# A change to a kernel

A Trainium2 kernel in Tile for eight cores. Each change is traced through the code before it is run; then its result is given, and at the end why.

## The inputs

From the reference program:

~~~python
kernel_name = 'mk_adaln_d1_jaxref_r4_a8c630'
_drawn_inputs = setup_float32
def setup_float32(seed: int=0):
    np.random.seed(seed)
    _w = jnp.asarray
    def _L0_attn_setup():
        import jax, jax.numpy as jnp
        import numpy as np
        B, S, DIM = (2, 512, 256)
        H, DH = (16, 64)
        WIN = 128
        key = jax.random.key(0)
        k1, k2, k3 = jax.random.split(key, 3)
        x = jax.random.normal(k1, (B, S, DIM), dtype=jnp.float32)
        Wqkv = jax.random.normal(k2, (DIM, 3 * H * DH), dtype=jnp.float32) * DIM ** (-0.5)
        Wout = jax.random.normal(k3, (H * DH, DIM), dtype=jnp.float32) * (H * DH) ** (-0.5)
        return {'x': x, 'Wqkv': Wqkv, 'Wout': Wout}
    _L0_attn_in = _L0_attn_setup()
    def _L0_ffn_setup():
        import math
        import jax, jax.numpy as jnp
        import numpy as np
        B, L, D, FF, E, K = (4, 512, 256, 1024, 8, 2)
        CAPACITY_FACTOR = 1.25
        T = B * L
        CAP = math.ceil(CAPACITY_FACTOR * T * K / E)
        key = jax.random.key(0)
        ks = jax.random.split(key, 7)
        return {'h': jax.random.normal(ks[0], (B, L, D), dtype=jnp.float32), 'gate_w': 0.02 * jax.random.normal(ks[1], (E, D), dtype=jnp.float32), 'gate_b': jnp.zeros((E,), dtype=jnp.float32), 'W1': 0.02 * jax.random.normal(ks[2], (E, D, FF), dtype=jnp.float32), 'b1': jnp.zeros((E, FF), dtype=jnp.float32), 'W2': 0.02 * jax.random.normal(ks[3], (E, FF, D), dtype=jnp.float32), 'b2': jnp.zeros((E, D), dtype=jnp.float32)}
    _L0_ffn_in = _L0_ffn_setup()
    _L0_c = _w((lambda *s: np.random.randn(*s).astype(np.float32) * 0.05)(2, 256))
    _L0_wmod = _w((lambda *s: np.random.randn(*s).astype(np.float32) * 0.05)(256, 6 * 256) * 256 ** (-0.5))
    _d = {'L0_attn_x': _L0_attn_in['x'], 'L0_attn_Wqkv': _L0_attn_in['Wqkv'], 'L0_attn_Wout': _L0_attn_in['Wout'], 'L0_ffn_gate_w': _L0_ffn_in['gate_w'], 'L0_ffn_gate_b': _L0_ffn_in['gate_b'], 'L0_ffn_W1': _L0_ffn_in['W1'], 'L0_ffn_b1': _L0_ffn_in['b1'], 'L0_ffn_W2': _L0_ffn_in['W2'], 'L0_ffn_b2': _L0_ffn_in['b2'], 'L0_c': _L0_c, 'L0_wmod': _L0_wmod}
    _x0 = _d['L0_attn_x']
    _d['L0_attn_x'] = jax.random.normal(jax.random.fold_in(jax.random.key(0), 1), (2, 2048, 256), dtype=_x0.dtype)
    del _x0
    return _d
def setup_float32(seed=0):
    import zlib
    import numpy as np
    out = dict(_drawn_inputs(seed))
    spreads = {'L0_ffn_gate_b': (0.0, 0.8), 'L0_ffn_b1': (0.0, 0.8), 'L0_ffn_b2': (0.0, 0.8)}
    factors = {'L0_ffn_gate_w': 5.811, 'L0_ffn_W1': 7.522, 'L0_ffn_W2': 6.024}
    for name, (base, spread) in spreads.items():
        noise = np.random.default_rng([zlib.crc32(name.encode()), seed]).standard_normal(out[name].shape)
        drawn = base * np.exp(spread * noise) if base else spread * noise
        out[name] = jnp.asarray(drawn.astype(out[name].dtype))
    for name, factor in factors.items():
        out[name] = (out[name] * factor).astype(out[name].dtype)
    return out
def setup_inputs():
    return {k: jnp.asarray(v).astype(jnp.bfloat16) for k, v in setup_float32(0).items()}
~~~

## The kernel

This version passes the check below. Parts that the changes do not touch are left out, as marked.

~~~python
import concourse.bass as bass
import concourse.tile as tile
from concourse import mybir
BF = mybir.dt.bfloat16
HF = mybir.dt.float16
F32 = mybir.dt.float32
U32 = mybir.dt.uint32
I32 = mybir.dt.int32
ACTF = mybir.ActivationFunctionType
ALU = mybir.AluOpType
# ... lines 11 to 16 stand in the diff
        "L0_c": ("core_a", None),
    }
def kernel(tc, ins, outs):
    nc = tc.nc
    x = ins["L0_attn_x"]
    Wqkv, Wout = ins["L0_attn_Wqkv"], ins["L0_attn_Wout"]
# ... lines 23 to 28 left out
    with tc.sbuf_pool(name="const", bufs=1) as cp, tc.sbuf_pool(name="work", bufs=2) as wp, \
            tc.psum_pool(name="ps", bufs=1) as pp:
        bufs = {"s": 3, "a": 4, "acc": 1}
        def psum(tag, shape, dt, name):
            return pp.tile(shape, dt, name=name, tag=tag, bufs=bufs[tag])
# ... lines 34 to 50 left out
        wout_sb = cp.tile([128, 8, 256], BF, name="wout_sb")
# ... lines 52 to 58 left out
        b2n = cp.tile([128, 256], BF, name="b2n")
        nc.gpsimd.memset(b2n[:], 0.0)
        nc.sync.dma_start(out=b2n[0:8, :], in_=b2[:, :])
        w1_sb = cp.tile([128, 8, 2, 1024], BF, name="w1_sb")
        w2_sb = cp.tile([128, 8, 8, 256], BF, name="w2_sb")
# ... lines 64 to 79 left out
        nc.gpsimd.affine_select(out=ident[:], in_=ones_f[:], compare_op=ALU.is_equal, fill=0.0, base=0,
                                pattern=[[-1, 128]], channel_multiplier=1)
        ones_b = cp.tile([128, 128], BF, name="ones_b")
        nc.vector.memset(ones_b[:], 1.0)
        tri_b = cp.tile([128, 128], BF, name="tri_b")
        nc.gpsimd.affine_select(out=tri_b[:], in_=ones_b[:], compare_op=ALU.is_ge, fill=0.0, base=0,
                                pattern=[[1, 128]], channel_multiplier=-1)
        iota8 = cp.tile([128, 8], F32, name="iota8")
# ... lines 88 to 95 stand in the diff
        nc.vector.memset(ptab[:, 0:1], 0.0)
        nc.vector.memset(ptab[:, 4:5], 0.0)
        flag = cp.tile([128, 1], F32, name="flag")
        nc.vector.tensor_copy(flag[:], ptab[:, bass.ds(pid_v, 1)])
        lt_i = cp.tile([128, 8, 8], F32, name="lt_i")
# ... lines 101 to 104 left out
        nc.vector.tensor_copy(ltm[:], lt_i[:].rearrange("p j r -> p (j r)")[:, bass.ds(pid_v * 8, 8)])
        fmask = cp.tile([128, 1], F32, name="fmask")
        nc.vector.tensor_scalar(out=fmask[:], in0=flag[:], scalar1=-1.0, scalar2=1e30, op0=ALU.add, op1=ALU.mult)
        one_c = cp.tile([128, 1], F32, name="one_c")
        nc.vector.memset(one_c[:], 1.0)
        zero8 = cp.tile([128, 8], F32, name="zero8")
# ... lines 111 to 115 left out
        ident_b = cp.tile([128, 128], BF, name="ident_b")
# ... lines 117 to 143 left out
        def gate(g, m):
            shape = list(m.shape)
# ... lines 146 to 157 left out
        h_n = cp.tile([128, 5, 256], HF, name="h_n")
        hT = cp.tile([128, 2, 640], HF, name="hT")
# ... lines 160 to 164 left out
        def ln1(blocks, between=lambda: None):
            n = len(blocks)
            lo, hi = min(blocks), max(blocks) + 1
# ... lines 168 to 182 left out
            nc.scalar.activation(out=h_n[:, last, :], in_=x_sb[:, last, :], func=ACTF.Identity, scale=rs1[:, last - lo:last - lo + 1],
                                 bias=nmr[:, 0:1])
            i0, i1 = lo, hi
            for k in range(2):
# ... lines 187 to 190 left out
                dst, src = hT[:, k, i0 * 128:i1 * 128], tp[:, 0:(i1 - i0) * 128]
# ... lines 192 to 204 left out
        def emit(g, n=1000):
            for _ in range(n):
                if next(g, "end") == "end":
                    return
# ... lines 209 to 213 left out
        v_sb = cp.tile([128, 5, 16, 65], HF, name="v_sb")
# ... lines 215 to 217 left out
        def v_half(j, hf):
            yield "psum"
            ps = psum(side[0], [128, 512], F32, "vps")
# ... lines 221 to 225 left out
            src = ps[:].rearrange("p (h d) -> p h d", d=64)
# ... lines 227 to 235 left out
        def qk_pair(hf, p):
            q0 = 256 * hf
            ps = psum("a", [128, 512], F32, "qps")
# ... lines 239 to 243 left out
            ps = psum("a", [128, 512], F32, "kps")
# ... lines 245 to 249 left out
        def attn_scores(hf, p):
            pss = [psum("s", [128, 512], F32, "sps%d" % h) for h in range(2)]
# ... lines 252 to 260 left out
            for b in range(2):
                sgn = 1 if b == 0 else -1
                nc.gpsimd.affine_select(out=pt[:, :, :, b, :], in_=pt[:, :, :, b, :], compare_op=ALU.is_ge, fill=0.0,
                                        base=(-1 if b == 0 else 0), pattern=[[0, 2], [0, 2], [-sgn, 128]],
                                        channel_multiplier=sgn)
# ... lines 266 to 291 left out
        def sums_in_range(hf):
            rec = rec_all[:, hf].rearrange("p a b c -> p (a b c)")
            cl = wp.tile([128, 32], F32, name="cl", bufs=1)
            nc.vector.tensor_scalar(out=cl[:], in0=rec, scalar1=1.0 / 32768.0, scalar2=64.0, op0=ALU.max, op1=ALU.min)
            yield
            eq = wp.tile([128, 32], F32, name="eq", bufs=1)
            nc.vector.tensor_tensor(out=eq[:], in0=cl[:], in1=rec, op=ALU.is_equal)
            yield "psum"
            ps = psum("a", [1, 32], F32, "okp")
            nc.tensor.matmul(ps[:], lhsT=one_c[:], rhs=eq[:], start=True, stop=True)
            yield
            ok = wp.tile([1, 1], I32, name="ok")
            nc.vector.tensor_reduce(out=ok[:], in_=ps[:], op=ALU.min, axis=AX.X)
            yield
            oks[hf] = nc.values_load_multi_w_load_instructions(ok[0:1, 0:1], min_val=0, max_val=128,
                                                               skip_runtime_bounds_check_because="a count of 128 rows")[1][0]
        def attend_safe(hf, acc):
# ... lines 309 to 319 left out
            with tc.For_i(0, 8) as p:
# ... lines 321 to 324 left out
                for i in range(2):
# ... lines 326 to 335 left out
                    for base, sgn in ((-1, 1), (128, -1)):
                        nc.gpsimd.affine_select(out=s3, in_=s3, compare_op=ALU.is_ge, fill=-1e30, base=base,
                                                pattern=[[0, 2], [sgn, 256]], channel_multiplier=-sgn)
# ... lines 339 to 362 left out
        b1f = cp.tile([128, 8, 8], F32, name="b1f")
# ... lines 364 to 387 left out
        def prep_gb():
            yield "psum"
            gp = psum(side[0], [128, 512], F32, "gp")
            mod_rows(gp, 0, 5)
            yield
            yield from gate(gb_b[:], gp[:, 0:256])
        def prep_gate():
# ... lines 395 to 398 left out
            ps = psum(side[0], [128, 256], BF, "gwp")
# ... lines 400 to 423 left out
        h2b = cp.tile([128, 4, 256], BF, name="h2b")
        lg = cp.tile([128, 4, 8], F32, name="lg")
        def post(hf, acc):
# ... lines 427 to 463 left out
        def modulate(i, on_dve):
            hm_ = wp.tile([128, 256], F32, name="hmod", bufs=2)
            if on_dve:
                nc.vector.scalar_tensor_tensor(out=hm_[:], in0=x1[:, i, :], scalar=mv2[:, i, 0:1], in1=cbR[:], op0=ALU.subtract, op1=ALU.mult)
                yield
                nc.vector.scalar_tensor_tensor(out=h2b[:, i, :], in0=hm_[:], scalar=rs2[:, i:i + 1], in1=sbR[:], op0=ALU.mult, op1=ALU.add)
            else:
                nc.scalar.activation(out=hm_[:], in_=x1[:, i, :], func=ACTF.Identity, scale=rs2[:, i:i + 1], bias=mb2[:, i:i + 1])
                yield
                nc.gpsimd.tensor_tensor(out=hm_[:], in0=hm_[:], in1=cbR[:], op=ALU.mult)
                yield
                nc.gpsimd.tensor_tensor(out=h2b[:, i, :], in0=hm_[:], in1=sbR[:], op=ALU.add)
            yield
        m8 = cp.tile([128, 4, 8], F32, name="m8")
        ix = cp.tile([128, 4, 8], U32, name="ix")
        oh = cp.tile([128, 4, 3, 8], BF, name="oh")
        slot = cp.tile([128, 4, 2], F32, name="slot")
# ... lines 481 to 486 stand in the diff
            bl = slice(2 * hf, 2 * hf + 2)
            for i in range(2 * hf, 2 * hf + 2):
                nc.vector.max(out=m8[:, i, :], in_=lg[:, i, :])
            yield
            for i in range(2 * hf, 2 * hf + 2):
                nc.vector.max_index(out=ix[:, i, :], in_max=m8[:, i, :], in_values=lg[:, i, :])
            yield
            nc.vector.tensor_tensor(out=oh[:, bl, 0:2, :], in0=ix[:, bl, 0:2].unsqueeze(3).to_broadcast([128, 2, 2, 8]),
                                    in1=iota8[:].unsqueeze(1).unsqueeze(1).to_broadcast([128, 2, 2, 8]), op=ALU.is_equal)
            yield
            nc.vector.tensor_tensor(out=oh[:, bl, 2, :], in0=oh[:, bl, 0, :], in1=oh[:, bl, 1, :], op=ALU.add)
            yield "psum"
            ps = psum("a", [128, 512], F32, "cps")
            f = lambda i: oh[:, 2 * hf + i].rearrange("p c e -> p (c e)")
            nc.tensor.matmul(ps[:, 48:72], lhsT=ones_b[:], rhs=f(0), start=True, stop=False)
            nc.tensor.matmul(ps[:, 48:72], lhsT=ones_b[:], rhs=f(1), start=False, stop=True)
            nc.tensor.matmul(ps[:, 0:24], lhsT=tri_b[:], rhs=f(0), start=True, stop=True)
            nc.tensor.matmul(ps[:, 24:48], lhsT=ones_b[:], rhs=f(0), start=True, stop=False)
            nc.tensor.matmul(ps[:, 24:48], lhsT=tri_b[:], rhs=f(1), start=False, stop=True)
            yield
            cc = cc_[hf]
# ... lines 508 to 524 stand in the diff
            yield
            sl2 = wp.tile([128, 2, 2, 8], F32, name="sl2")
            nc.vector.tensor_tensor(out=sl2[:], in0=sl[:].unsqueeze(2).to_broadcast([128, 2, 2, 8]), in1=oh[:, bl, 0:2, :], op=ALU.mult)
            yield
            nc.vector.tensor_reduce(out=slot[:, bl, :], in_=sl2[:], op=ALU.add, axis=AX.X)
            yield
        def probs():
            ex = wp.tile([128, 4, 8], F32, name="ex", bufs=1)
            nc.vector.tensor_tensor(out=ex[:], in0=m8[:], in1=m8[:, :, 0:1].to_broadcast([128, 4, 8]), op=ALU.subtract)
            yield
            nc.scalar.activation(out=ex[:], in_=ex[:], func=ACTF.Exp)
            yield
            yield
            se = wp.tile([128, 4, 1], F32, name="se", bufs=1)
            nc.vector.tensor_reduce(out=se[:], in_=ex[:], op=ALU.add, axis=AX.X)
            yield
            nc.vector.reciprocal(out=se[:], in_=se[:])
            yield
            nc.vector.tensor_tensor(out=prb[:], in0=ex[:, :, 0:2], in1=se[:].to_broadcast([128, 4, 2]), op=ALU.mult)
            yield
        ybT = [cp.tile([128, 2, 768], BF, name="ybT%d" % h) for h in range(2)]
        ytiles = []
        engs = {"pe": (nc.tensor, ENG.PE), "act": (nc.scalar, ENG.Activation), "dve": (nc.vector, ENG.DVE)}
        one_i = cp.tile([1, 2], I32, name="one_i")
        nc.vector.memset(one_i[:], 1)
        nc.vector.memset(one_i[:, 1:2], 256)
        why = "constants, or counts and bases of 256 tokens"
        consts = {key: nc.values_load_multi_w_load_instructions(one_i[0:1, :], engines=[et], min_val=1, max_val=256,
                                                                skip_runtime_bounds_check_because=why)[1]
                  for key, (_, et) in engs.items()}
        def y_psum(tag):
# ... lines 556 to 563 stand in the diff
            if waiting and not psum_ok:
                return
            waiting.clear()
            while chain:
                try:
                    if next(chain[0]):
                        waiting.append(1)
# ... lines 571 to 678 stand in the diff
            cnt2 = cp.tile([128, 16], F32, name="cnt2")
            nc.vector.tensor_tensor(out=cnt2[:], in0=cc_[0][:, 2, 0:16], in1=cc_[1][:, 2, 0:16], op=ALU.add)
            with tc.collective(replica_groups=[list(range(8))], shared_outs=[every[:]], sems=1) as cc:
                (recv,) = cc.sems
                inc = cc.remote_dma_broadcast_einops(every[:], cnt2[:], remote_sem=recv, repeat="R p f -> S p R f")
                cc.wait_inc(recv, inc, acquire=[every[:]])
            yield
        def keep_weights():
            base = cp.tile([128, 16], F32, name="base")
            ev2 = cp.tile([128, 16, 8], F32, name="ev2")
            nc.vector.tensor_tensor(out=ev2[:], in0=every[:].rearrange("p r f -> p f r"),
                                    in1=ltm[:].unsqueeze(1).to_broadcast([128, 16, 8]), op=ALU.mult)
# ... lines 691 to 694 left out
            nc.vector.tensor_tensor(out=base1[:], in0=base[:], in1=cc_[0][:, 2, 0:16], op=ALU.add)
            pos = cp.tile([128, 4, 16], F32, name="pos")
            for hf, b in ((0, base), (1, base1)):
                nc.vector.tensor_tensor(out=pos[:, 2 * hf:2 * hf + 2, :], in0=cc_[hf][:, 0:2, 0:16],
                                        in1=b[:].unsqueeze(1).to_broadcast([128, 2, 16]), op=ALU.add)
                yield
            nc.vector.scalar_tensor_tensor(out=pos[:], in0=pos[:], scalar=CAP, in1=oh[:, :, 0:2, :].rearrange("p i c e -> p i (c e)"),
                                           op0=ALU.is_le, op1=ALU.mult)
            yield
            nc.vector.tensor_reduce(out=cw[:], in_=pos[:].rearrange("p i (c e) -> p i c e", c=2), op=ALU.add, axis=AX.X)
            yield
# ... lines 706 to 712 stand in the diff
            ohs_ = late["ohs"]
            for i in range(2):
                for ch in range(2):
                    nc.gpsimd.tensor_scalar(out=ohs_[:, hf, i, ch, :], in0=iotaS[:], scalar1=slot[:, 2 * hf + i, ch:ch + 1], scalar2=None,
                                            op0=ALU.is_equal)
                    yield
        def diagonals(hf):
            if hf == 0:
                late["diag"] = wp.tile([128, 4, 2, 128], BF, name="diag", tag="ohw", bufs=1)
            diag = late["diag"]
            for i in range(2):
                for ch in range(2):
                    b = 2 * hf + i
                    nc.vector.tensor_scalar(out=diag[:, b, ch, :], in0=ident_b[:], scalar1=cw[:, b, ch:ch + 1], scalar2=None, op0=ALU.mult)
                yield
        def weights(hf):
            ohs_, diag = late["ohs"], late["diag"]
            for j in range(2):
                wps = psum("a", [128, 2, 256], F32, "wps")
                for s in range(2):
                    for i in range(2):
                        for ch in range(2):
                            q = 2 * j + s
                            nc.tensor.matmul(wps[:, s, i * 128:(i + 1) * 128], lhsT=ohs_[:, hf, i, ch, q * 128:(q + 1) * 128],
                                             rhs=diag[:, 2 * hf + i, ch, :], start=(ch == 0), stop=(ch == 1))
                    yield
# ... lines 739 to 744 stand in the diff
                yt = psum("a", [128, 2, 256], BF, "ytp")
                for s in range(2):
                    for k in range(2):
                        q = 2 * j + s
                        nc.tensor.transpose(yt[:, s, k * 128:(k + 1) * 128], ybT[hf][:, k, q * 128:(q + 1) * 128], ident_b[:])
                yield
                nc.vector.tensor_tensor(out=yb[:, 2 * j:2 * j + 2, :], in0=yt[:], in1=gb_b[:].unsqueeze(1).to_broadcast([128, 2, 256]), op=ALU.mult)
                yield
            yield
            for i in range(2):
                ps = psum("a", [128, 256], F32, "fps")
                for s in range(4):
                    nc.tensor.matmul(ps[:], lhsT=ohT[hf][:, s, i * 128:(i + 1) * 128], rhs=yb[:, s, :], start=(s == 0), stop=(s == 3))
# ... lines 758 to 763 stand in the diff
            fin = cp.tile([128, 2, 8, 256], BF, name="fin%d" % hf, tag="wqkv_sb" if hf == 0 else "kq")
            with tc.collective(replica_groups=[list(range(8))], shared_outs=[fin[:, 0], fin[:, 1]], sems=2) as cc:
                for w in work:
                    emit(w)
                incs = [cc.remote_dma_broadcast_einops(fin[:, i], res[hf][:, i, :], remote_sem=cc.sems[i], repeat="R p f -> S p R f")
                        for i in range(2)]
                for i in range(2):
                    cc.wait_inc(cc.sems[i], incs[i], acquire=[fin[:, i]])
            for i in range(2):
                nc.sync.dma_start(out=of[:, :, 2 * hf + i, :], in_=fin[:, i])
        for j in (1, 2, 0):
            for h in range(2):
                emit(v_half(j, h))
        seq = [(hf, p) for hf in range(2) for p in range(8)]
        pts, os_, oTs, accs = {}, {}, {}, {}
        N = len(seq)
        def at(t, n, mid=lambda: None):
            ns = [n] * 4 if isinstance(n, int) else list(n)
            def rest(psum_ok=False):
                for _ in range(ns.pop(0)):
                    fill(psum_ok or t >= 9 or side[0] == "acc")
            def project(u):
                hf, p = seq[u]
                if p == 0:
                    accs[hf] = psum("acc", [128, 2, 256], F32, "acc")
                attn_proj(p, oTs.pop(u), accs[hf])
            if t + 1 < N:
                qk_pair(*seq[t + 1])
                if t == 11:
                    while chain:
                        fill()
                    project(7)
                    with tc.If(oks[0] < 128, preferred_fallthrough_block=True):
                        attend_safe(0, accs[0])
                    chain.extend([post(0, accs[0]), routing(0)])
                rest(True)
            if t - 2 in pts:
                os_[t - 2] = attn_av(*seq[t - 2], pts.pop(t - 2))
                rest()
            if t < N:
                pts[t] = attn_scores(*seq[t])
                rest()
            mid()
            if t - 3 in os_:
                oTs[t - 3] = attn_tr(*seq[t - 3], os_.pop(t - 3))
# ... lines 809 to 815 stand in the diff
        for t in range(9):
            if t == 4:
                side[0] = "a"
            at(t, 1 if t < 6 else 2)
            if 2 <= t:
                nc.gpsimd.tensor_tensor(out=woutg[:, t - 2, :], in0=wout_sb[:, t - 2, :], in1=ga_b[:], op=ALU.mult)
        nc.gpsimd.tensor_tensor(out=woutg[:, 7, :], in0=wout_sb[:, 7, :], in1=ga_b[:], op=ALU.mult)
        while chain:
            fill()
        chain.append(sums_in_range(0))
        at(9, (0, 0, 0, 1))
        at(10, (1, 1, 1, 0))
        at(11, (2, 0, 1, 3))
        m0, m1 = modulate(0, False), modulate(1, True)
        at(12, (1, 1, 0, 2))
        emit(m1, 1)
        at(13, (2, 1, 1, 1), lambda: emit(m0, 2))
        at(14, (1, 1, 1, 1), lambda: emit(m0))
        at(15, (0, 0, 0), lambda: (emit(m1), ex.load(0), ex.pick(0), ex.pick(1)))
        while chain:
            fill()
        ex.gather(0)
        y_psum("a")
        at(16, 0)
        ex.pick(2)
# ... lines 841 to 881 stand in the diff
~~~

## The check

Each version is built for the chip and then run in the instruction-level simulator with its race detector on. The run must end, and the outputs must be finite and agree with the reference within bounds. A version can fail by a data race, a semaphore race, a deadlock, NaN or inf, wrong values, a read of memory that it has not written, or a refusal by the build. The simulator fills memory that was never written with NaN and refuses most reads of bytes that still belong to an earlier tile. Tile gives a tile its slot at its first write; tiles of one tag take their slots in the order in which the code first writes them, while other ready work may be reordered; a deadlock over slots is found when the kernel is built.

## Change 1, to the kernel above

~~~diff
--- before.py
+++ after.py
@@ -11,6 +11,7 @@
 AX = mybir.AxisListType
 ENG = mybir.EngineType
 CAP = 640.0
+E0 = 4
 def input_shard_spec():
     return {
         "L0_attn_x": ("core_a", None, None),
@@ -88,8 +89,8 @@
         nc.gpsimd.iota(iota8[:], pattern=[[1, 8]], base=0, channel_multiplier=0, allow_small_or_imprecise_dtypes=True)
         iotaS = cp.tile([128, 512], HF, name="iotaS")
         nc.gpsimd.iota(iotaS[:], pattern=[[1, 512]], base=1, channel_multiplier=0, allow_small_or_imprecise_dtypes=True)
-        iota1 = cp.tile([128, 256], HF, name="iota1")
-        nc.gpsimd.iota(iota1[:], pattern=[[1, 256]], base=1, channel_multiplier=0, allow_small_or_imprecise_dtypes=True)
+        iota1 = cp.tile([128, 512], HF, name="iota1")
+        nc.gpsimd.iota(iota1[:], pattern=[[1, 512]], base=1, channel_multiplier=0, allow_small_or_imprecise_dtypes=True)
         nc.gpsimd.memset(b1n[64:128, :], 0.0)
         ptab = cp.tile([128, 8], F32, name="ptab")
         nc.vector.memset(ptab[:], 1.0)
@@ -481,6 +482,9 @@
         prb = cp.tile([128, 4, 2], F32, name="prb")
         cc_ = [cp.tile([128, 3, 24], F32, name="cc%d" % h) for h in range(2)]
         nb = [cp.tile([128, 2, 8], I32, name="nb%d" % h) for h in range(2)]
+        n0m = cp.tile([128, 8], F32, name="n0m")
+        nc.vector.memset(n0m[:], 0.0)
+        n0i = cp.tile([128, 8], I32, name="n0i")
         incs = {}
         done = set()
         def routing(hf):
@@ -508,17 +512,31 @@
             nc.vector.tensor_copy(cc[:].rearrange("p i f -> p (i f)"), ps[:, 0:72])
             yield
             n_e = cc[:, 2, 16:24]
-            nc.vector.tensor_scalar(out=nb[hf][:, 0, :], in0=n_e, scalar1=1.0, scalar2=None, op0=ALU.max)
             inc = incs[hf] = wp.tile([128, 8], F32, name="inc")
-            nc.vector.tensor_tensor_scan(out=inc[:], data0=n_e, data1=zero8[:], initial=0.0, op0=ALU.add, op1=ALU.add)
-            yield
-            nc.vector.tensor_tensor(out=nb[hf][:, 1, :], in0=inc[:], in1=n_e, op=ALU.subtract)
-            done.add(hf)
+            if hf == 0:
+                nc.vector.tensor_scalar(out=nb[0][:, 0, :], in0=n_e, scalar1=1.0, scalar2=None, op0=ALU.max)
+                nc.vector.tensor_tensor_scan(out=inc[:], data0=n_e, data1=zero8[:], initial=0.0, op0=ALU.add, op1=ALU.add)
+                yield
+                nc.vector.tensor_tensor(out=nb[0][:, 1, :], in0=inc[:], in1=n_e, op=ALU.subtract)
+                yield
+                nc.vector.tensor_copy(n0m[:, E0:8], n_e[:, E0:8])
+                nc.vector.tensor_copy(n0i[:], n_e)
+            else:
+                nr = wp.tile([128, 8], F32, name="nr", bufs=1)
+                m = 8 - E0
+                nc.vector.tensor_copy(nr[:, 0:m], n_e[:, E0:8])
+                nc.vector.tensor_copy(nr[:, m:8], n_e[:, 0:E0])
+                nc.vector.scalar_tensor_tensor(out=nb[1][:, 0, :], in0=n_e, scalar=1.0, in1=n0m[:], op0=ALU.max, op1=ALU.add)
+                yield
+                nc.vector.tensor_tensor_scan(out=inc[:], data0=nr[:], data1=zero8[:], initial=0.0, op0=ALU.add, op1=ALU.add)
+                nc.vector.tensor_tensor(out=nb[1][:, 1, E0:8], in0=inc[:, 0:m], in1=nr[:, 0:m], op=ALU.subtract)
+                nc.vector.tensor_tensor(out=nb[1][:, 1, 0:E0], in0=inc[:, m:8], in1=nr[:, m:8], op=ALU.subtract)
+                done.add(1)
             yield
         def places(hf):
             bl = slice(2 * hf, 2 * hf + 2)
             cc, inc = cc_[hf], incs[hf]
-            nc.vector.tensor_tensor(out=inc[:], in0=inc[:], in1=cc[:, 2, 16:24], op=ALU.subtract)
+            nc.vector.tensor_copy(inc[:], nb[hf][:, 1, :])
             yield
             sl = wp.tile([128, 2, 8], F32, name="sl")
             nc.vector.tensor_tensor(out=sl[:], in0=cc[:, 0:2, 16:24], in1=inc[:].unsqueeze(1).to_broadcast([128, 2, 8]), op=ALU.add)
@@ -556,8 +574,6 @@
             y = psum(tag, [128, 2, 256], F32, "y_" + tag)
             nc.tensor.matmul(y[:].rearrange("p a b -> p (a b)"), lhsT=wz[:, 0:128], rhs=wz[:], start=True, stop=True)
             ytiles.append(y)
-        def ytile(e):
-            return ytiles[0 if e % 2 == 0 or e == 1 else 1]
         chain = []
         waiting = []
         def fill(psum_ok=True):
@@ -571,108 +587,181 @@
                     return
                 except StopIteration:
                     chain.pop(0)
+        late = {}
+        jobs = [(0, e) for e in range(E0)] + [(2, e) for e in range(E0, 8)] + [(1, e) for e in range(E0)]
+        G = len(jobs)
         class Experts:
             def __init__(self, rates):
                 self.rates = rates
                 self.shp, self.ns, self.base, self.posr = {}, {}, {}, {}
                 self.ohe, self.xg, self.hm = {}, {}, {}
             def load(self, hf):
-                self.posr[hf] = wp.tile([128, 2, 8], F32, name="posr")
-                nc.vector.tensor_tensor(out=self.posr[hf][:], in0=cc_[hf][:, 0:2, 16:24], in1=oh[:, 2 * hf:2 * hf + 2, 2, :], op=ALU.mult)
-                ld = lambda r, et, lo, hi: nc.values_load_multi_w_load_instructions(
-                    nb[hf][0:1, r, :], engines=[et], min_val=lo, max_val=hi, skip_runtime_bounds_check_because=why)[1]
-                self.ns[hf] = {key: ld(0, engs[key][1], 1, 256) for key in ("dve", "pe", "act")}
-                self.base[hf] = ld(1, ENG.Activation, 0, 512)
-            def pick(self, e):
+                self.posr[hf] = wp.tile([128, 2, 8], F32, name="posr%d" % hf, bufs=1)
+                oh2 = oh[:, 2 * hf:2 * hf + 2, 2, :]
+                if hf == 0:
+                    nc.vector.tensor_tensor(out=self.posr[0][:], in0=cc_[0][:, 0:2, 16:24], in1=oh2, op=ALU.mult)
+                else:
+                    p1 = wp.tile([128, 2, 8], F32, name="posq", bufs=1)
+                    nc.vector.tensor_tensor(out=p1[:], in0=cc_[1][:, 0:2, 16:24], in1=n0m[:].unsqueeze(1).to_broadcast([128, 2, 8]), op=ALU.add)
+                    nc.vector.tensor_tensor(out=self.posr[1][:], in0=p1[:], in1=oh2, op=ALU.mult)
+                ld = lambda ap, et, lo, hi: nc.values_load_multi_w_load_instructions(
+                    ap, engines=[et], min_val=lo, max_val=hi, skip_runtime_bounds_check_because=why)[1]
+                es = slice(0, E0 if hf == 0 else 8)
+                self.ns[hf] = {key: ld(nb[hf][0:1, 0, es], engs[key][1], 1, 512) for key in ("dve", "pe", "act")}
+                self.base[hf] = ld(nb[hf][0:1, 1, :], ENG.Activation, 0, 512)
+                if hf == 1:
+                    self.n0 = ld(n0i[0:1, E0:8], ENG.Activation, 0, 256)
+            def pick(self, g):
+                hf, e = jobs[g]
+                both = hf == 2
+                src = self.ns[min(hf, 1)]
                 for key in ("dve", "pe", "act"):
                     eng = engs[key][0]
                     one, step = consts[key]
-                    n = self.ns[e // 8][key][e % 8]
-                    r = (e % 4) * 2
-                    self.shp[key, e] = eng.shape_register(r)
-                    if key == "act":
-                        eng.move_shape([self.shp[key, e]], [[(one, n)]])
+                    n = src[key][e]
+                    r = (g % 4) * 2
+                    self.shp[key, g] = eng.shape_register(r)
+                    if key == "act" or (both and key == "dve"):
+                        eng.move_shape([self.shp[key, g]], [[(one, n)]])
                     elif key == "pe":
-                        self.shp["pe0", e] = eng.shape_register(r + 1)
-                        eng.move_shape([self.shp[key, e], self.shp["pe0", e]], [[(one, n)], [(0, n)]])
+                        self.shp["pe0", g] = eng.shape_register(r + 1)
+                        eng.move_shape([self.shp[key, g], self.shp["pe0", g]], [[(one, n)], [(0, n)]])
                     else:
-                        self.shp["dve2", e] = eng.shape_register(r + 1)
-                        eng.move_shape([self.shp[key, e], self.shp["dve2", e]], [[(one, n)], [(step, 2), (one, n)]])
-                sdve = self.shp["dve", e]
-                self.ohe[e] = []
-                for i in range(2):
-                    o = wp.tile([128, 256], BF, name="ohe%d" % i, bufs=3)
-                    nc.vector.tensor_scalar(out=o[:].shape_from_register(sdve), in0=iota1[:].shape_from_register(sdve),
-                                            scalar1=self.posr[e // 8][:, i, e % 8:e % 8 + 1], scalar2=None, op0=ALU.is_equal)
-                    self.ohe[e].append(o)
-            def gather(self, e):
-                hf, spe = e // 8, self.shp["pe", e]
-                ps = psum("a", [128, 2, 256], F32, "xps")
-                ohe = self.ohe.pop(e)
+                        self.shp["dve2", g] = eng.shape_register(r + 1)
+                        eng.move_shape([self.shp[key, g], self.shp["dve2", g]], [[(one, n)], [(step, 2), (one, n)]])
+                sdve = self.shp["dve", g]
+                self.ohe[g] = []
+                for b in ((0, 1), (2, 3), (0, 1, 2, 3))[hf]:
+                    wide = 512 if both else 256
+                    if both:
+                        tag = "h_n" if b < 2 else "hT"
+                        if tag not in late:
+                            late[tag] = cp.tile([128, 2, 512], BF, name="ohm" + tag, tag=tag)
+                        o = late[tag][:, b % 2, :] if g % 2 == 0 else wp.tile([128, 512], BF, name="ohm%d" % b, bufs=1)[:]
+                    else:
+                        o = wp.tile([128, 256], BF, name="ohe%d" % (b % 2), bufs=3)[:]
+                    nc.vector.tensor_scalar(out=o.shape_from_register(sdve), in0=iota1[:, 0:wide].shape_from_register(sdve),
+                                            scalar1=self.posr[b // 2][:, b % 2, e:e + 1], scalar2=None, op0=ALU.is_equal)
+                    self.ohe[g].append((b, o))
+            def gather(self, g):
+                hf, e = jobs[g]
+                spe = self.shp["pe", g]
+                ohe = self.ohe.pop(g)
+                both = hf == 2
+                if both:
+                    if "xgm" not in late:
+                        late["xgm"] = cp.tile([128, 2, 2, 512], BF, name="xgm", tag="wout_sb")
+                    xg = late["xgm"][:, g % 2]
+                    pss = [psum(tag, [128, 512], F32, "xps")[:] for tag in ("a", "acc")]
+                else:
+                    xg = wp.tile([128, 2, 256], BF, name="xg", bufs=3)
+                    ps = psum("a", [128, 2, 256], F32, "xps")
+                    pss = [ps[:, 0, :], ps[:, 1, :]]
                 for k in range(2):
-                    for i in range(2):
-                        nc.tensor.matmul(ps[:, k, :].shape_from_register(spe), lhsT=h2b[:, 2 * hf + i, k * 128:(k + 1) * 128],
-                                         rhs=ohe[i][:].shape_from_register(spe), start=(i == 0), stop=(i == 1))
-                xg = wp.tile([128, 2, 256], BF, name="xg", bufs=3)
-                s2 = self.shp["dve2", e]
-                nc.vector.tensor_copy(xg[:].shape_from_register(s2), ps[:].shape_from_register(s2))
-                self.xg[e] = xg
-            def mm1(self, e, f0):
-                spe, sact, sdve2 = self.shp["pe", e], self.shp["act", e], self.shp["dve2", e]
-                xg = self.xg[e]
-                hm = self.hm.setdefault(e, [])
+                    for i, (b, o) in enumerate(ohe):
+                        nc.tensor.matmul(pss[k].shape_from_register(spe), lhsT=h2b[:, b, k * 128:(k + 1) * 128],
+                                         rhs=o.shape_from_register(spe), start=(i == 0), stop=(i == len(ohe) - 1))
+                if both:
+                    sd, sa_ = self.shp["dve", g], self.shp["act", g]
+                    nc.vector.tensor_copy(xg[:, 0, :].shape_from_register(sd), pss[0].shape_from_register(sd))
+                    nc.scalar.activation(out=xg[:, 1, :].shape_from_register(sa_), in_=pss[1].shape_from_register(sa_), func=ACTF.Identity)
+                else:
+                    s2 = self.shp["dve2", g]
+                    nc.vector.tensor_copy(xg[:].shape_from_register(s2), ps[:].shape_from_register(s2))
+                self.xg[g] = xg
+            def rest(self, g, i):
+                for _ in range(self.rates[jobs[g][0]][i]):
+                    fill()
+            def mm1(self, g, f0):
+                hf, e = jobs[g]
+                spe, sact = self.shp["pe", g], self.shp["act", g]
+                xg = self.xg[g]
+                hm = self.hm.setdefault(g, [])
+                if hf == 2:
+                    sd = self.shp["dve", g]
+                    for f in range(f0, f0 + 4):
+                        on_act = f % 2 == 0
+                        o = psum("s" if on_act else "a", [128, 512], F32, "hps")
+                        for k in range(2):
+                            nc.tensor.matmul(o[:].shape_from_register(spe), lhsT=w1_sb[:, e, k, f * 128:(f + 1) * 128],
+                                             rhs=xg[:, k, :].shape_from_register(spe), start=(k == 0), stop=(k == 1))
+                        if on_act:
+                            m = wp.tile([128, 512], BF, name="hw%d" % f, tag="hm%d" % f, bufs=2)
+                        else:
+                            if "hv" not in late:
+                                late["hv"] = cp.tile([128, 2, 4, 512], BF, name="hv", tag="v_sb")
+                            m = late["hv"][:, g % 2, f // 2, :]
+                        if on_act:
+                            nc.scalar.activation(out=m[:].shape_from_register(sact), in_=o[:].shape_from_register(sact),
+                                                 func=ACTF.Relu, bias=b1f[:, e, f:f + 1])
+                        else:
+                            nc.vector.tensor_scalar(out=m.shape_from_register(sd), in0=o[:].shape_from_register(sd),
+                                                    scalar1=b1f[:, e, f:f + 1], scalar2=0.0, op0=ALU.add, op1=ALU.max)
+                            self.rest(g, f // 2 % 2)
+                        hm.append(m[:] if on_act else m)
+                    return
+                sdve2 = self.shp["dve2", g]
                 for f in (f0, f0 + 2):
                     on_act = f == f0
                     o = psum("s" if on_act else "a", [128, 2, 256], F32, "hps")
                     for j in range(2):
                         for k in range(2):
-                            nc.tensor.matmul(o[:, j, :].shape_from_register(spe), lhsT=w1_sb[:, e % 8, k, (f + j) * 128:(f + j + 1) * 128],
+                            nc.tensor.matmul(o[:, j, :].shape_from_register(spe), lhsT=w1_sb[:, e, k, (f + j) * 128:(f + j + 1) * 128],
                                              rhs=xg[:, k, :].shape_from_register(spe), start=(k == 0), stop=(k == 1 and on_act))
                         if not on_act:
-                            c0 = e % 8 * 8 + f + j
+                            c0 = e * 8 + f + j
                             nc.tensor.matmul(o[:, j, :].shape_from_register(spe), lhsT=b1n[:],
-                                             rhs=ident_b[:, c0:c0 + 1].to_broadcast([128, 256]).shape_from_register(self.shp["pe0", e]),
+                                             rhs=ident_b[:, c0:c0 + 1].to_broadcast([128, 256]).shape_from_register(self.shp["pe0", g]),
                                              start=False, stop=True)
                     m = wp.tile([128, 2, 256], BF, name="hm%d" % f, bufs=2)
                     if on_act:
                         for j in range(2):
                             nc.scalar.activation(out=m[:, j, :].shape_from_register(sact), in_=o[:, j, :].shape_from_register(sact),
-                                                 func=ACTF.Relu, bias=b1f[:, e % 8, f + j:f + j + 1])
-                        for _ in range(self.rates[e // 8][0]):
-                            fill()
+                                                 func=ACTF.Relu, bias=b1f[:, e, f + j:f + j + 1])
                     else:
                         nc.vector.tensor_scalar(out=m[:].shape_from_register(sdve2), in0=o[:].shape_from_register(sdve2),
                                                 scalar1=0.0, scalar2=None, op0=ALU.max)
-                        for _ in range(self.rates[e // 8][1]):
-                            fill()
+                    self.rest(g, 0 if on_act else 1)
                     hm += [m[:, 0, :], m[:, 1, :]]
-            def mm2(self, e, k):
-                spe, hm = self.shp["pe", e], self.hm[e]
+            def y(self, g, k):
+                if jobs[g][0] == 2:
+                    return ytiles[k][:].rearrange("p a b -> p (a b)")
+                return ytiles[g % 2][:, k, :]
+            def mm2(self, g, k):
+                e = jobs[g][1]
+                spe, hm, y = self.shp["pe", g], self.hm[g], self.y(g, k)
                 for f in range(8):
-                    nc.tensor.matmul(ytile(e)[:, k, :].shape_from_register(spe), lhsT=w2_sb[:, e % 8, f, k * 128:(k + 1) * 128],
+                    nc.tensor.matmul(y.shape_from_register(spe), lhsT=w2_sb[:, e, f, k * 128:(k + 1) * 128],
                                      rhs=hm[f].shape_from_register(spe), start=(f == 0), stop=False)
-                nc.tensor.matmul(ytile(e)[:, k, :].shape_from_register(spe), lhsT=b2n[:, k * 128:(k + 1) * 128],
-                                 rhs=ident_b[:, e % 8:e % 8 + 1].to_broadcast([128, 256]).shape_from_register(self.shp["pe0", e]),
+                nc.tensor.matmul(y.shape_from_register(spe), lhsT=b2n[:, k * 128:(k + 1) * 128],
+                                 rhs=ident_b[:, e:e + 1].to_broadcast([128, y.shape[1]]).shape_from_register(self.shp["pe0", g]),
                                  start=False, stop=True)
-            def store(self, e):
-                nc.scalar.copy(out=ybT[e // 8][:, :, bass.ds(self.base[e // 8][e % 8], 256)], in_=ytile(e)[:])
-            def step(self, e, mid=()):
-                if e + 2 < 16:
-                    self.pick(e + 2)
-                if e + 1 < 16:
-                    self.gather(e + 1)
-                if e < 16:
-                    self.mm1(e, 0)
+            def store(self, g, k):
+                hf, e = jobs[g]
+                if hf == 2:
+                    y = self.y(g, k)
+                    nc.scalar.copy(out=ybT[0][:, k, bass.ds(self.base[0][e], 256)], in_=y[:, 0:256])
+                    nc.scalar.copy(out=ybT[1][:, k, bass.ds(self.base[1][e], 256)], in_=y[:, bass.ds(self.n0[e - E0], 256)])
+                elif k == 1:
+                    nc.scalar.copy(out=ybT[hf][:, :, bass.ds(self.base[hf][e], 256)], in_=ytiles[g % 2][:])
+            def step(self, g, mid=(), pick=True):
+                if g + 2 < G and pick:
+                    self.pick(g + 2)
+                if g + 1 < G:
+                    self.gather(g + 1)
+                if g < G:
+                    self.mm1(g, 0)
                 for m in mid:
                     m()
-                if 0 <= e - 2:
-                    self.store(e - 2)
-                if 0 <= e - 1:
-                    self.mm2(e - 1, 0)
-                if e < 16:
-                    self.mm1(e, 4)
-                if 0 <= e - 1:
-                    self.mm2(e - 1, 1)
+                if 0 <= g - 2:
+                    self.store(g - 2, 1)
+                if 0 <= g - 1:
+                    self.mm2(g - 1, 0)
+                if g < G:
+                    self.mm1(g, 4)
+                if 0 <= g - 1:
+                    self.store(g - 1, 0)
+                    self.mm2(g - 1, 1)
         every = cp.tile([128, 8, 16], F32, name="every")
         cw = cp.tile([128, 4, 2], F32, name="cw")
         def exchange_counts():
@@ -706,7 +795,6 @@
             nc.vector.tensor_tensor(out=cw[:], in0=cw[:], in1=prb[:], op=ALU.mult)
             yield
         ohT = [cp.tile([128, 4, 256], BF, name="ohT%d" % h) for h in range(2)]
-        late = {}
         def slots(hf):
             if hf == 0:
                 late["ohs"] = cp.tile([128, 2, 2, 2, 512], BF, name="ohs", tag="kT")
@@ -739,6 +827,7 @@
                 nc.scalar.copy(out=ohT[hf][:, 2 * j:2 * j + 2, :], in_=wps[:])
                 yield
         res = [cp.tile([128, 2, 256], BF, name="res%d" % h) for h in range(2)]
+        combined = set()
         def combine(hf):
             yb = wp.tile([128, 4, 256], BF, name="yb", bufs=1)
             for j in range(2):
@@ -758,6 +847,8 @@
                 yield
                 yield
                 nc.vector.tensor_tensor(out=res[hf][:, i, :], in0=ps[:], in1=x1[:, 2 * hf + i, :], op=ALU.add)
+                if i == 1:
+                    combined.add(hf)
                 yield
         of = out[:, :, :].rearrange("b s d -> (b s) d").rearrange("(r i p) d -> p r i d", r=8, p=128)
         def send(hf, work=()):
@@ -809,7 +900,7 @@
             if t - 4 in oTs:
                 project(t - 4)
             rest(True)
-        ex = Experts(((1, 2), (1, 1)))
+        ex = Experts(((2, 2), (2, 2), (1, 1)))
         qk_pair(0, 0)
         side[0] = "acc"
         chain.extend([prep_ga(), ln1((3, 4)), v_half(3, 0), v_half(3, 1), v_half(4, 0), v_half(4, 1), prep_gate(), prep_sb()])
@@ -841,41 +932,50 @@
         ex.gather(1)
         ex.mm1(0, 0)
         at(17, 0)
-        chain.append(sums_in_range(1))
+        g1 = sums_in_range(1)
+        emit(g1, 2)
         ex.mm1(0, 4)
+        emit(g1, 1)
         at(18, 0)
+        emit(g1, 1)
         def guard():
+            at(19, 0)
+            emit(g1)
             with tc.If(oks[1] < 128, preferred_fallthrough_block=True):
                 attend_safe(1, accs[1])
-            p1 = post(1, accs[1])
-            emit(p1, 1)
-            chain.extend([p1, routing(1), modulate(2, False), modulate(3, False), places(0), places(1), probs(), exchange_counts(),
-                          slots(0), slots(1), prep_gb()])
-        ex.step(1, [lambda: at(19, 0)])
-        while chain:
+            chain.extend([post(1, accs[1]), routing(1), modulate(2, True), modulate(3, True)])
             fill()
-        ex.step(2, [guard])
-        ex.step(3)
-        y_psum("acc")
-        for g in range(4, 6):
-            ex.step(g)
+            fill()
+        ex.step(1, [guard])
+        y_psum("a")
+        ex.step(2, pick=False)
         while 1 not in done:
             fill()
         ex.load(1)
-        ex.step(6)
-        ex.step(7)
+        while chain:
+            fill()
+        ex.pick(4)
+        chain.extend([places(0), places(1), probs(), exchange_counts(), slots(0), slots(1), prep_gb()])
+        ex.step(3)
+        for g in range(4, 7):
+            ex.step(g)
         while chain:
             fill()
         chain.extend([keep_weights(), diagonals(0), weights(0)])
+        ex.step(7)
         ex.step(8)
+        while chain:
+            fill()
         ex.step(9)
         chain.extend([combine(0), diagonals(1), weights(1)])
-        for g in range(10, 17):
+        for g in range(10, G + 1):
             ex.step(g)
-            if g == 14:
+            if g == 11:
+                while 0 not in combined:
+                    fill()
                 send(0)
         while chain:
             fill()
-        ex.store(15)
+        ex.store(G - 1, 1)
         send(1, [combine(1)])
         order.__exit__(None, None, None)
~~~

### Trace

1. Hunks in order.
 - `E0 = 4`; `iota1` grows to 512 fp16 columns.
 - New `n0m`, `n0i`. `routing` splits by half and writes `nb`, `inc`, `nr`. `places` copies `nb[hf][:, 1, :]` into `inc`.
 - `ytile` goes; `late` moves up; `jobs` has 12 entries: (0,0..3), (2,4..7), (1,0..3).
 - `load`, `pick`, `gather`, `mm1`, `mm2`, `store`, `step` gain a merged form with reused tags `h_n`, `hT`, `wout_sb`, `v_sb`, `hm%d`, new `ohm%d`, and PSUM tags a, acc, s.
 - `combined` gates `send(0)`. The tail is reordered, and the second y tile comes from tag a.

2. Positions. Does a merged expert number its tokens consistently? `posr[0]` holds 1..n0 for half 0. `posr[1]` holds `(cc + n0m) * oh2`, so n0+1..n0+n1, and 0 where unselected. `iota1` runs 1..512, exact in fp16. Take n0=60, n1=70: the count is `max(70,1)+60` = 130, and the last position is 130. With n1=0 the count is n0+1 and the extra column gathers zero. The maximum is 512, the tile width and the load's bound. For e<4, `n0m` is 0 from its memset, so jobs 8..11 are plain half 1.

3. Bases. Half 0 keeps the scan over e=0..7. Half 1 scans `nr` = (e4..e7, e0..e3) and writes exclusive sums back to `nb[1][:, 1, 4:8]` and `[0:4]`. All eight are written before `done.add(1)`. Jobs store ybT[1] in the order 4..7 then 0..3, so bases ascend and each 256-wide store's excess is overwritten by the next. Half 0 stores 0..3 then 4..7, ascending too. Each half has 512 slots, the last store ends at most at 768, and `combine` reads 0..511, all covered. `places` uses the same bases, so slots agree with the stores.

4. Is `nb[0]` ready for `ex.load(0)` inside `at(15)`? The new yield in `routing(0)` comes after `nb[0][:, 1, :]` and only delays `n0m` and `n0i`; the needed call is the eighth, as before the change. The next `while chain: fill()` writes `n0m` and `n0i` before `routing(1)` and `load(1)` read them.

5. Shape registers. r = (g%4)*2. `pick(4)` runs after step 2; job 0's last use is `mm2(0,1)` in step 1. `step(2, pick=False)` leaves pick 4 for later, then step 3 picks 5. A merged pick lacks `dve2`; merged gather and mm1 use only `dve`, `act`, `pe`, and mm2 also `pe0`, which the pe branch sets. All keys exist.

6. Reused SBUF. Merged one-hots for g=4,6 use `late["h_n"]`, `late["hT"]` (2048 bytes in 2560); g=5,7 use `ohm0..3`, one buffer each. Gather 5 is in step 4 and pick 7 in step 5, so the single buffer is read before rewriting in program order. `xgm` is 4096 bytes, the size of `wout_sb`; `hv` is 8192 in 10400. `hw%d` takes tags hm0, hm2, hm4, hm6 at the old 1024 bytes. The old tenants' printed readers (`woutg`, attention) precede, and `attend_safe(1)` is issued in `guard` before `pick(4)`. Left-out lines show no later use that could be checked. In a tag with one slot (`h_n`, `hT`, `wout_sb`, `v_sb`) a same-tag first write waits for the old tile's release.

7. PSUM slots. Banks are s 3 + a 4 + acc 1 = 8. Both y tiles now sit in a, leaving two. Does this deadlock? Merged gather takes one a and acc, and reads both at once. mm1 reads each `o` before `self.rest`, so a fill never runs with a main a tile unread. The printed chain generators that then take an a tile (`routing`, `prep_gb`, `weights`, `combine`) hold one across a yield. Two suffice. `post` is left out, so its own count cannot be formed. The acc slot: `post(1)` is drained by `while chain: fill()` before gather 4, so accs[1] is released first. `okp` is live across `at(18, 0)`, when only one y tile exists; two a slots remain beside it.

8. y tiles at the transitions. Job 3 uses ytiles[1]; merged job 4 uses ytiles[0] for k=0 and ytiles[1] for k=1. Step 4 stores job 2. Step 5: `store(3,1)`, `mm2(4,0)`, `store(4,0)`, `mm2(4,1)`. Step 6: `store(4,1)`, then `mm2(5,0)` after k=0 was stored in step 5. Step 9: `store(7,1)`, then `mm2(8,0)`. Step 12 does `mm2(11,·)`, and `ex.store(G - 1, 1)` ends it. Nothing is overwritten unread.

9. Unwritten PSUM? `store` reads `y[:, 0:256]` and `y[:, n0:n0+256]`, with n0 at most 256, so it ends within 512. Columns past n are not written by that job's mm2, but `y_psum` runs a full 512-column matmul on each bank first; the excess is finite. The Trainium skill's PSUM page says a starting matmul clears bits over the bank, not data. mm2's k groups are sequential, so the half jobs' sharing of a bank loses no open sum. Merged gather uses two banks.

10. Operand rules. Merged evacuations are VectorE and ScalarE on PSUM, bf16 out to SBUF; GpSimd gets none. Matmul width is at most 512 fp32, one bank. The b2n rhs broadcasts to `y.shape[1]` = 512 for merged and 256 otherwise.

11. Order of the tail. `g1` is stepped: two yields, the matmul after `mm1(0,4)`, the reduce after `at(18)`, and the load of `oks[1]` after `at(19)`; the If follows. All of pass 15's attention comes by `at(17)`. h2b blocks 2 and 3 are drained before gather 4. `combine(0)` joins after step 9, where `store(7,1)` finished ybT[0]. `weights(0)` is drained before step 9. `while 0 not in combined` finds a non-empty chain. `late["ohs"]` is made by `slots(0)` after `at(19)`.

12. Space: new bytes are about 4 KiB of `ohm`, 512 of `iota1`, and small tiles; the full total cannot be formed from the printed lines.

13. Forecast: no printed line leads to a fault. The riskiest new access is the merged store at offset n0, closed by `y_psum` zeroing both banks and by the ascending bases. The remaining doubt is two free a slots against the unprinted `post`, and space.

Verdict before the run: it passes the check (chance of passing: 75 in 100).

### Result

The version passed the check.

## Why change 1 passed

A near version read memory that it had not written, or went out of bounds:

~~~text
concourse.bass_interp.WorkerFailure: Worker process crashed during simulation: 1 (exit code 1), 2 (exit code 1), 4 (exit code 1), 5 (exit code 1), 6 (exit code 1), 7 (exit code 1)
Worker 1 raised RuntimeError: Attempt to read data for sbuf tensor res0_325 (id: 84) accessed memory that's uninitialized
(The other workers' errors are in this exception's `raised`, and on stderr.)
~~~

From that version to this one:

~~~diff
--- before.py
+++ after.py
@@ -828,4 +828,5 @@
                 yield
         res = [cp.tile([128, 2, 256], BF, name="res%d" % h) for h in range(2)]
+        combined = set()
         def combine(hf):
             yb = wp.tile([128, 4, 256], BF, name="yb", bufs=1)
@@ -847,4 +848,6 @@
                 yield
                 nc.vector.tensor_tensor(out=res[hf][:, i, :], in0=ps[:], in1=x1[:, 2 * hf + i, :], op=ALU.add)
+                if i == 1:
+                    combined.add(hf)
                 yield
         of = out[:, :, :].rearrange("b s d -> (b s) d").rearrange("(r i p) d -> p r i d", r=8, p=128)
@@ -898,5 +901,5 @@
                 project(t - 4)
             rest(True)
-        ex = Experts(((2, 2), (1, 1), (1, 1)))
+        ex = Experts(((2, 2), (2, 2), (1, 1)))
         qk_pair(0, 0)
         side[0] = "acc"
@@ -969,4 +972,6 @@
             ex.step(g)
             if g == 11:
+                while 0 not in combined:
+                    fill()
                 send(0)
         while chain:
~~~

The easiest place to break is `send(0)`, which the new tail calls inside the expert loop. It broadcasts `res[0][:, i, :]`, and only `combine(0)` writes that tile, one `next` per `fill()`. `combine(0)` writes block 0 on its eighth call and block 1 on its eleventh.

`chain` is empty when `combine(0)` joins after `ex.step(9)`, so its fills come from steps 10 and 11 alone. Each step rests four times: two `mm1` calls, two rests each. Both jobs are half 1, so `self.rates[1]` applies. The near version's `(1, 1)` gives 8 fills. Block 0 is then written, but block 1 is still missing when `send(0)` is emitted, so the broadcast stands before its writer in code order. That fits the message: `res0_325` "accessed memory that's uninitialized". Which block the read hit is likely the second; the message does not say.

Here `(2, 2)` gives 16 fills, past the eleventh. `while 0 not in combined:` makes this independent of the count, since `combined.add(hf)` runs only after block 1 is emitted. With these rates its body is not entered.

The deciding rule, that a read emitted before its write gets unwritten bytes, comes from the code's order and the message. Either line alone should suffice (not run).

On a chip. No chip run of this version is shown, and a pass in the simulator leaves that open.

The trace in hindsight. The forecast was right. Step 11 decided it, but without counting fills. Its "finds a non-empty chain" is true but decides nothing: after 16 fills `weights(1)` is still in `chain`, yet the eleventh call has already added 0 to `combined`, so the loop is not entered. Its "All of pass 15's attention comes by `at(17)`" is false: `attn_av` comes there, `attn_tr` in `at(18)`, `project` in `at(19)`.

Step 13 names the store at offset n0 as riskiest; the near run points to `send(0)`.

The byte sums of step 6, the call count of step 4 and the store order of step 8 recount correctly. Step 7 rested on the unprinted `post`, and step 12 on an unformed total; the result settles both for the build and the simulator.

To carry over. When a change moves a send between steps that drain generators by a fixed number of fills, count the calls its source's last write needs against the fills before it, or find the loop that waits for that write to be emitted.
